# A change to a kernel

A Trainium2 kernel in raw Bass. Each change is traced through the code before it is run; then its result is given, and at the end why.

## The kernel

This version passes the check below. Parts that the changes do not touch are left out, as marked.

~~~python
from contextlib import ExitStack
import concourse.bass as bass
from concourse import mybir
ALU = mybir.AluOpType
ACT = mybir.ActivationFunctionType
AX = mybir.AxisListType
F32 = mybir.dt.float32
F32R = mybir.dt.float32r
BF16 = mybir.dt.bfloat16
I32 = mybir.dt.int32
U32 = mybir.dt.uint32
P = 128
ALPHA, LIMIT = 1.702, 7.0
NEG = -1.0e30
EXPONENT_BITS = 0x7F800000
FP8_LEAST_NORMAL = 2.0 ** -6
FP8_GRID = 1.5 * 2.0 ** 20
ROW_BIG = 1.0e6
def later(n, s, k, unroll, count):
    if isinstance(n, int) and n == count - 1:
        return None
    return n + 1, (s + 1) % unroll, k + (1 if s == unroll - 1 else 0)
def steps_peeled(eng, count, unroll, step):
    last = count // unroll - 1
    for n in range(2 * unroll):
        step(n, n % unroll, n // unroll)
    with eng.Fori(2, last) as k:
        for s in range(unroll):
            step(k * unroll + s, s, k)
    for s in range(unroll):
        step(last * unroll + s, s, last)
    return last
def ds(i, n=1):
    return bass.ds(i, n)
def wait_count(eng, semaphore, count):
    if not isinstance(count, int) or count > 0:
        eng.wait_ge(semaphore, count)
def wait_alone(eng, semaphore, count, passed, passed_count):
    eng.wait_ge(passed, passed_count)
    eng.wait_ge(semaphore, count)
def steps(eng, count, unroll, step):
    for n in range(2 * unroll):
        step(n, n % unroll, n // unroll)
    with eng.Fori(2, count // unroll) as k:
        for s in range(unroll):
            step(k * unroll + s, s, k)
def earlier(n, s, k, back, unroll):
    if isinstance(n, int) and n < back:
        return None
    return n - back, (s - back) % unroll, k - (1 if s < back else 0)
def adaln_ffn_kernel(nc, x, zx, zy, zr, kinds, router_w, gate_up_w, gate_up_b, down_w, down_b,
                     w1, b1, v, ffn_k, in_scale, k_scale, ffn_b, out):
    B, S, H = x.shape
    E = router_w.shape[1]
    I = down_w.shape[1]
    A = w1.shape[1]
    F = ffn_k.shape[1]
    GU = 2 * I
    TB = S // P
    NT = B * TB
    KH, KI = H // P, I // P
    assert B == E and H == I == F == 256 and TB == 4 and B % 2 == 0
    UNROLL = 4
    MOST = (2 * B * S - E) // P + E
    NB = -(-MOST // UNROLL) * UNROLL
    T = B * S
    GT = 8
    MW = 2 * S - P
    x_v = x.rearrange("b (t p) h -> b p t h", p=P)
    out_v = out.rearrange("b (t p) h -> b p t h", p=P)
    gate_up_v = gate_up_w.rearrange("e (k p) f -> e p k f", p=P)
    down_v = down_w.rearrange("e (k p) h -> e p k h", p=P)
    u_rows = nc.dram_tensor("u_rows", [T, H], F32).ap()
    y_rows = nc.dram_tensor("y_rows", [2 * T, H], F32).ap()
    u_v = u_rows.rearrange("(b t p) h -> b p t h", p=P, t=TB)
    y_v = y_rows.rearrange("(c b t p) h -> c b p t h", p=P, t=TB, b=B)
    score_rows = nc.dram_tensor("score_rows", [B, S], F32).ap()
    max_rows = nc.dram_tensor("max_rows", [B, S], F32).ap()
    with ExitStack() as ctx:
        def sem(name):
            return ctx.enter_context(nc.semaphore(name))
        def memory(scope):
            return lambda name, shape, dt=F32: scope.enter_context(nc.sbuf_tensor(name, shape, dt))
        bank = [ctx.enter_context(nc.psum_tensor(f"bank{i}", [P, 512], F32)) for i in range(8)]
        sb = memory(ctx)
        X = sb("X", [P, NT, H])
        tok_w = sb("tok_w", [P, 2, NT])
        ident = sb("ident", [P, P])
        with ExitStack() as ab:
            sb = memory(ab)
            gu_hi = sb("gu_hi", [P, E, KH, GU], F32R)
# ... lines 92 to 99 left out
            slot_dst = sb("slot_dst", [P, NB], U32)
            with ExitStack() as a:
                sb = memory(a)
                x_hi = sb("x_hi", [P, 2, TB, H], F32R)
# ... lines 104 to 153 left out
                blk_e = sb("blk_e", [1, NB])
            with ExitStack() as b_:
                sb = memory(b_)
                rows = sb("rows", [P, UNROLL, H])
# ... lines 158 to 189 left out
        row_max = sb("row_max", [B, S])
        with ExitStack() as c1:
            sb = memory(c1)
            picks = sb("picks", [P, 2, 2, TB, H])
# ... lines 194 to 202 left out
            k_grid = sb("k_grid", [P, KH, F])
        with ExitStack() as c2:
            sb = memory(c2)
            neg_max = sb("neg_max", [P, 2, S])
# ... lines 207 to 320 left out
        ZX, ZY, ZR, ZRN, SLOPE = range(5)
# ... lines 322 to 327 left out
        W_DMAS, BIAS_DMAS, PLACE_DMAS = 2, 2, 6
        MIDDLE, FIRST, LAST, BEFORE, AFTER = range(5)
        N_CONST_A = 8
        DIFF_STEPS = 14
        N_Z = 9
        C_DMAS = 6
        GROUPS = 2 * NT // GT
        block = ctx.enter_context(nc.Block())
        @block.sync
        def _(sp):
# ... lines 338 to 342 left out
            def load(n, s, k):
                wait_count(sp, x_hi_ready, n - 1)
                sp.dma_start(X[:, ds(n * TB, TB), 0:H],
                             x_v[ds(n)].rearrange("b p t h -> (b p) t h")).then_inc(x_loaded[s], 16)
                wait_count(sp, gu_used, n - 1)
                sp.dma_start(raw_gu[:, s], gate_up_v[ds(n)].rearrange("e p k f -> (e p) k f")).then_inc(w_loaded[s], 16)
                wait_count(sp, dn_used, n - 1)
                sp.dma_start(raw_dn[:, s], down_v[ds(n)].rearrange("e p k h -> (e p) k h")).then_inc(w_loaded[s], 16)
            steps(sp, B, 2, load)
            sp.wait_ge(bias_step, 5)
            for half in range(2):
# ... lines 354 to 366 left out
            def load_y(n, s, k):
                for c, used in enumerate((mix_step, mixed)):
                    wait_count(sp, used, n - 1)
                    sp.dma_start(picks[:, s, c],
                                 y_v[c, ds(n)].rearrange("b p t h -> (b p) t h")).then_inc(y_loaded[c][s], 16)
                if (last := earlier(n, s, k, 1, 2)) is not None:
                    keep(*last)
                if (last := earlier(n, s, k, 3, 2)) is not None:
                    keep_row(*last)
            def keep(n, s, k):
                sp.wait_ge(mixed, n + 1)
                sp.dma_start(X[:, ds(n * TB, TB), 0:H], mix[:, s]).then_inc(mixed_kept[s], 16)
            def keep_row(n, s, k):
                sp.wait_ge(row_ready, n + 1)
                sp.dma_start(score_rows[ds(n), :], score_row[0:1, s, :]).then_inc(row_stored[s], 16)
            steps(sp, B, 2, load_y)
            for dst, src in ((kind_i[:], kinds.rearrange("(b o) -> b o", o=1)),
                             (kind_row_i[:, 0, :], kinds.rearrange("(o b) -> o b", o=1)),
# ... lines 385 to 400 left out
            def spread_max(n, s, k):
                wait_count(sp, expo_ready, TB * (n - 1))
                sp.dma_start(neg_max[:, s, :],
                             max_rows[ds(n), :].rearrange("b s -> (b s)").partition_broadcast(P)).then_inc(max_loaded[s], 16)
            steps(sp, B, 2, spread_max)
        @block.gpsimd
        def _(pool):
# ... lines 408 to 432 left out
            def step_a(n, s, k):
                xn = X[:, ds(n * TB, TB), :]
                pool.wait_ge(x_hi_ready, n + 1)
                pool.tensor_tensor(x_lo[:, s], xn[:, :, 0:H], x_hi[:, s].bitcast(F32),
                                   ALU.subtract).then_inc(x_lo_ready, 1)
                wait_count(pool, flow_step, 2 * n)
                pool.tensor_tensor(pair[:, :, 1:H - 1], xn[:, :, 0:H - 2], xn[:, :, 2:H],
                                   ALU.add).then_inc(pair_ready, 1)
                pool.tensor_tensor(pair[:, :, 0:H:H - 1], xn[:, :, 1:H - 1:H - 3], xn[:, :, 1:H - 1:H - 3],
                                   ALU.add).then_inc(pair_ready, 1)
                pool.wait_ge(hi_ready, 2 * n + 2)
                pool.tensor_tensor(dn_lo[:, ds(n)].rearrange("p e k h -> p (e k) h"), raw_dn[:, s],
                                   dn_hi[:, ds(n)].bitcast(F32).rearrange("p e k h -> p (e k) h"),
                                   ALU.subtract).then_inc(dn_used, 1)
            steps(pool, B, 2, step_a)
            for g in range(GROUPS):
                pool.wait_ge(is_b_ready, 2 * g + 1)
# ... lines 450 to 454 left out
            for s in range(2):
                pool.wait_ge(u_kept[s], 16 * (B // 2))
            AHEAD = 2 * UNROLL
            for n in range(NB + AHEAD):
                if n < NB:
                    s = n % UNROLL
                    wait_count(pool, rowT_psum, n - UNROLL + 1)
                    pool.indirect_dma_start(
                        out=rows[:, s, :], out_offset=None, in_=u_rows,
                        in_offset=bass.IndirectOffsetOnAxis(ap=slot_src[:, n:n + 1], axis=0),
                    ).then_inc(rows_loaded[s], 16)
                m = n - AHEAD
                if m >= 0:
                    pool.wait_ge(outs_ready, m + 1)
                    pool.indirect_dma_start(
                        out=y_rows, out_offset=bass.IndirectOffsetOnAxis(ap=slot_dst[:, m:m + 1], axis=0),
                        in_=outs[:, m % UNROLL, :], in_offset=None, bounds_check=2 * T - 1,
                        oob_is_err=False).then_inc(outs_stored[m % UNROLL], 16)
            for s in range(UNROLL):
                pool.wait_ge(outs_stored[s], 16 * (NB // UNROLL))
            pool.memset(X_hi[:, :, H:H + 2].bitcast(F32), 1.0).then_inc(ends_set, 1)
            pool.memset(X_lo[:, :, H:H + 2].bitcast(F32), 0.0).then_inc(ends_set, 1)
            def x_low(n, s, k):
                pool.wait_ge(X_hi_ready, n + 1)
                pool.tensor_tensor(X_lo[:, ds(n * TB, TB), 0:H], mix[:, s],
                                   X_hi[:, ds(n * TB, TB), 0:H].bitcast(F32), ALU.subtract).then_inc(X_lo_ready, 1)
            steps(pool, B, 2, x_low)
            pool.memset(masks[:], 0.0).then_inc(tables, 1)
            pool.memset(ident_b[:], 0.0).then_inc(tables, 1)
            pool.iota(counts_i[:], [[P, TB]], base=1, channel_multiplier=1).then_inc(tables, 1)
            pool.wait_ge(tables, 3)
            for i, (op, sign) in enumerate(((ALU.is_ge, 1), (ALU.is_ge, -1), (ALU.not_equal, 1))):
                pool.affine_select(out=masks[:, i], in_=masks[:, i], compare_op=op, fill=NEG,
                                   base=sign * (P - S), pattern=[[sign, MW]],
                                   channel_multiplier=-sign).then_inc(tables, 1)
            pool.affine_select(out=ident_b[:], in_=ident_b[:], compare_op=ALU.not_equal, fill=1.0, base=0,
                               pattern=[[-1, P]], channel_multiplier=1).then_inc(tables, 1)
            def step_c(n, s, k):
                if (last := earlier(n, s, k, 3, 2)) is not None:
                    store(*last)
                pool.wait_ge(grid_ready, n + 1)
                pool.tensor_tensor(scaled[:], scaled[:], grid[:], ALU.add).then_inc(lifted, 1)
                pool.wait_ge(lifted, n + 1)
                wait_count(pool, quantT_psum, n)
                pool.tensor_tensor(quant[:], scaled[:], grid[:], ALU.subtract).then_inc(quant_ready, 1)
                if (last := earlier(n, s, k, 2, 2)) is not None:
                    add_up(*last)
            def add_up(n, s, k):
                pool.wait_ge(ffn_sum_ready, n + 1)
                if not (isinstance(n, int) and n < 2):
                    pool.wait_ge(result_stored[s], 16 * k)
                pool.tensor_tensor(result[:, s], X[:, ds(n * TB, TB), 0:H], ffn_sum[:],
                                   ALU.add).then_inc(result_ready, 1)
            def store(n, s, k):
                pool.wait_ge(result_ready, n + 1)
                pool.dma_start(out_v[ds(n)].rearrange("b p t h -> (b p) t h"),
                               result[:, s]).then_inc(result_stored[s], 16)
            steps(pool, B, 2, step_c)
            store(B - 3, 1, B // 2 - 2)
            add_up(B - 2, 0, B // 2 - 1)
            store(B - 2, 0, B // 2 - 1)
            add_up(B - 1, 1, B // 2 - 1)
            store(B - 1, 1, B // 2 - 1)
            for s in range(2):
                pool.wait_ge(result_stored[s], 16 * (B // 2))
        @block.scalar
        def _(a):
            def step_a(n, s, k):
                after, last = later(n, s, k, 2, B), earlier(n, s, k, 1, 2)
                if after is not None:
                    x_rounded(*after)
                if last is not None:
                    keep(*last)
                weights_rounded(n, s, k)
                if last is not None:
                    transposed(*last)
                if after is not None:
                    flow_begun(*after)
            def x_rounded(n, s, k):
                a.wait_ge(x_loaded[s], 16 * (k + 1))
                wait_count(a, lap_ready, 2 * (n - 1))
                a.activation(x_hi[:, s], X[:, ds(n * TB, TB), 0:H], ACT.Copy).then_inc(x_hi_ready, 1)
            def flow_begun(n, s, k):
                if not (isinstance(n, int) and n < 2):
                    a.wait_ge(u_kept[s], 16 * k)
                    a.wait_ge(uT_psum, 2 * n - 2)
                a.activation(flow[:, s], X[:, ds(n * TB, TB), 0:H], ACT.Identity, scale=zs[:, ZRN, ds(n)],
                             bias=zs[:, SLOPE, ds(n)]).then_inc(flow_ready, 1)
            def weights_rounded(n, s, k):
                a.wait_ge(w_loaded[s], 16 * W_DMAS * (k + 1))
                a.activation(gu_hi[:, ds(n)].rearrange("p e k (two i) -> p (e k) two i", two=2),
                             raw_gu[:, s].rearrange("p k (i two) -> p k two i", two=2), ACT.Copy).then_inc(hi_ready, 1)
                a.activation(dn_hi[:, ds(n)].rearrange("p e k h -> p (e k) h"), raw_dn[:, s],
                             ACT.Copy).then_inc(hi_ready, 1)
            def keep(n, s, k):
                a.wait_ge(u_ready, n + 1)
                a.dma_start(u_v[ds(n)].rearrange("b p t h -> (b p) t h"), flow[:, s]).then_inc(u_kept[s], 16)
            def transposed(n, s, k):
                wait_count(a, logits_psum, n)
                for half in range(KH):
                    a.wait_ge(uT_psum, 2 * n + half + 1)
                    a.activation(uT[:, half], uT_bank[half][:], ACT.Copy).then_inc(uT_ready, 1)
# ... lines 557 to 565 left out
            def rows_rounded(n, s, k):
                d = s % 2
                a.wait_ge(rowT_psum, n + 1)
                a.activation(rowT_hi[:, d], bank[2 + d][:, 0:KH * P].rearrange("p (k n) -> p k n", k=KH),
                             ACT.Copy).then_inc(rowT_hi_ready, 1)
            def step_b(n, s, k):
                if (last := earlier(n, s, k, 2, UNROLL)) is not None:
                    transposed_act(*last)
                if (after := later(n, s, k, UNROLL, NB)) is not None:
                    rows_rounded(*after)
                if (last := earlier(n, s, k, 3, UNROLL)) is not None:
                    finish_down(*last)
                activate(n, s, k)
            def activate(n, s, k):
                a.wait_ge(gate_ready, n + 1)
                a.activation(tanh[:, s % 2], gate[:, s % 2], ACT.Tanh, scale=ALPHA).then_inc(tanh_ready, 1)
            def transposed_act(n, s, k):
                a.wait_ge(actT_psum, n + 1)
                a.activation(actT_hi[:, s % 2],
                             bank[4 + s % 2][:, 0:KI * P].rearrange("p (k n) -> p k n", k=KI),
                             ACT.Copy).then_inc(actT_hi_ready, 1)
            def finish_down(n, s, k):
                a.wait_ge(down_psum, n + 1)
                if not (isinstance(n, int) and n < UNROLL):
                    a.wait_ge(outs_stored[s], 16 * k)
                a.activation(outs[:, s, :], bank[6 + s % 2][:, 0:H], ACT.Copy).then_inc(outs_ready, 1)
            rows_rounded(0, 0, 0)
            K = steps_peeled(a, NB, UNROLL, step_b)
# ... lines 594 to 596 left out
            transposed_act(NB - 1, UNROLL - 1, K)
            finish_down(NB - 1, UNROLL - 1, K)
            a.wait_ge(w1_loaded, 48)
            a.activation(w1_hi[:], w1_sb[:], ACT.Copy).then_inc(w1_split, 1)
            def scores_of(n, s, k):
                a.wait_ge(mixed, n + 1)
                a.activation(X_hi[:, ds(n * TB, TB), 0:H], mix[:, s], ACT.Copy).then_inc(X_hi_ready, 1)
                for half in range(KH):
                    a.wait_ge(xT_psum, 2 * n + half + 1)
                    a.activation(xT_hi[:, s, half], bank[2 * s + half][:], ACT.Copy).then_inc(xT_hi_ready, 1)
                if (last := earlier(n, s, k, 1, 2)) is not None:
                    hide(*last)
                if (last := earlier(n, s, k, 2, 2)) is not None:
                    copy_row(*last)
            def hide(n, s, k):
                a.wait_ge(hidden_psum, n + 1)
                a.activation(hidden[:, s], bank[4 + s][0:A, :], ACT.Tanh, bias=b1_sb[:, 0:1]).then_inc(hidden_ready, 1)
            def copy_row(n, s, k):
                a.wait_ge(score_psum, n + 1)
                if not (isinstance(n, int) and n < 2):
                    a.wait_ge(row_stored[s], 16 * k)
                a.activation(score_row[:, s, :], bank[6 + s][0:1, :], ACT.Copy).then_inc(row_ready, 1)
            K = steps_peeled(a, B, 2, scores_of)
            copy_row(B - 2, 0, K)
            hide(B - 1, 1, K)
            copy_row(B - 1, 1, K)
            a.wait_ge(col_psum, 1)
            a.activation(score_col[:], bank[0][:, 0:TB * B].rearrange("p (t b) -> p t b", b=B),
                         ACT.Copy).then_inc(col_ready, 1)
            a.wait_ge(col_ready, 1)
            def pool_of(n, s, k):
                for l in range(TB):
                    wait_count(a, probs_lo_ready, TB * n + l - 1)
                    a.wait_ge(expo_ready, TB * n + l + 1)
                    wait_count(a, pool_psum, TB * (n - 1))
                    a.activation(probs_hi[:, s, l], expo[:, l % 2], ACT.Exp, bias=score_col[:, l, ds(n)])
                    a.activation(probs[:, l % 2], expo[:, l % 2], ACT.Exp,
                                 bias=score_col[:, l, ds(n)]).then_inc(probs_ready, 1)
                if (last := earlier(n, s, k, 2, 2)) is not None:
                    finish(*last)
            def finish(n, s, k):
                a.wait_ge(quantT_psum, n + 1)
                wait_count(a, ffn_psum, 2 * n)
                a.activation(quantT[:], bank[4][:].bitcast(BF16).rearrange("p (k n) -> p k n", k=KH),
                             ACT.Copy).then_inc(quantT_ready, 1)
                wait_count(a, ffn_sum_ready, n)
                for g in range(2):
                    a.wait_ge(ffn_psum, 2 * n + g + 1)
                    a.activation(ffn[:, 2 * g:2 * g + 2, :], bank[5 + g][:].rearrange("p (t f) -> p t f", f=F),
                                 ACT.Copy, scale=scales[:, 2:3]).then_inc(ffn_ready, 1)
            steps(a, B, 2, pool_of)
            finish(B - 2, 0, 0)
            finish(B - 1, 1, 0)
        @block.tensor
        def _(pe):
            def step_a(n, s, k):
                if (last := earlier(n, s, k, 2, 2)) is not None:
                    route(*last)
                pe.wait_ge(x_lo_ready, n + 1)
                wait_count(pe, u_ready, n - 1)
                for g in range(2):
                    own = ((FIRST, MIDDLE), (MIDDLE, LAST))[g]
                    both, one, into, source = ((AFTER, BEFORE, 1, 0), (BEFORE, AFTER, 0, 3))[g]
                    pe.matmul(lap[s][g][:], diff[:, both], x_hi[:, s, 1:3, :], start=True, stop=False)
                    for half in (x_hi, x_lo):
                        pe.matmul(lap[s][g][:, into * H:(into + 1) * H], diff[:, one], half[:, s, source, :],
                                  start=False, stop=False)
                        for t in range(2):
                            pe.matmul(lap[s][g][:, t * H:(t + 1) * H], diff[:, own[t]], half[:, s, 2 * g + t, :],
                                      start=False, stop=False)
                    mm = pe.matmul(lap[s][g][:], diff[:, both], x_lo[:, s, 1:3, :], start=False, stop=True)
                    mm.then_inc(lap_ready, 1)
                if (last := earlier(n, s, k, 1, 2)) is not None:
                    u_transposed(*last)
            def u_transposed(n, s, k):
                pe.wait_ge(u_ready, n + 1)
                wait_count(pe, uT_ready, 2 * n)
                for half in range(KH):
                    for t in range(TB):
                        mm = pe.transpose(uT_bank[half][:, t * P:(t + 1) * P],
                                          flow[:, s, t, half * P:(half + 1) * P], ident[:])
                    mm.then_inc(uT_psum, 1)
            def route(n, s, k):
                wait_count(pe, logits_ready, n)
                pe.wait_ge(uT_ready, 2 * n + 2)
                for t in range(TB):
                    for half in range(KH):
                        mm = pe.matmul(logit_bank[:, t, :], uT[:, half, t * P:(t + 1) * P], router_sb[:, half, :],
                                       start=(half == 0), stop=(half == KH - 1))
                mm.then_inc(logits_psum, 1)
            pe.wait_ge(pool_const, N_CONST_A)
            pe.wait_ge(matrix_ready, 1)
            pe.wait_ge(router_loaded, 16)
            steps(pe, B, 2, step_a)
            route(B - 2, 0, 0)
            u_transposed(B - 1, 1, 0)
# ... lines 693 to 704 left out
            def rows_transposed(n, s, k):
                pe.wait_ge(rows_loaded[s], 16 * (k + 1))
                for half in range(KH):
                    mm = pe.transpose(bank[2 + s % 2][:, half * P:(half + 1) * P],
                                      rows[:, s, half * P:(half + 1) * P], ident[:])
                mm.then_inc(rowT_psum, 1)
            def split_product(acc, hi, lo, w_hi, w_lo, bias, expert, parts):
                pe.matmul(acc, ones2[:], bias, start=True, stop=False)
                for part in range(parts):
                    for left, right in ((hi, w_hi), (lo, w_hi), (hi, w_lo)):
                        mm = pe.matmul(acc, left[:, part, :],
                                       right[:, ds(expert), part, :].rearrange("p e f -> p (e f)"),
                                       start=False, stop=(part == parts - 1 and right is w_lo))
                return mm
            def gate_up(n, s, k, expert):
                d = s % 2
                pe.wait_ge(rowT_lo_ready, n + 1)
                split_product(bank[d][:], rowT_hi[:, d], rowT_lo[:, d], gu_hi, gu_lo,
                              gu_bias[:, :, ds(expert), :].rearrange("r two e i -> r two (e i)"), expert, KH).then_inc(gu_psum, 1)
            def act_transposed(n, s, k):
                d = s % 2
                pe.wait_ge(act_ready, n + 1)
                for half in range(KI):
                    mm = pe.transpose(bank[4 + d][:, half * P:(half + 1) * P],
                                      act[:, d, half * P:(half + 1) * P], ident[:])
                mm.then_inc(actT_psum, 1)
            def down(n, s, k, expert):
                d = s % 2
                pe.wait_ge(actT_lo_ready, n + 1)
                split_product(bank[6 + d][:, 0:H], actT_hi[:, d], actT_lo[:, d], dn_hi, dn_lo,
                              dn_bias[:, ds(expert), :].rearrange("r e h -> r (e h)"), expert, KI).then_inc(down_psum, 1)
            def expert_of(n):
                return pe.value_load(block_expert[0:1, ds(n)], min_val=0, max_val=E - 1)
            def step_b(n, s, k):
                expert = expert_of(n)
                if (last := earlier(n, s, k, 3, UNROLL)) is not None:
                    down(*last, expert_of(last[0]))
                if (last := earlier(n, s, k, 2, UNROLL)) is not None:
                    act_transposed(*last)
                if (after := later(n, s, k, UNROLL, NB)) is not None:
                    rows_transposed(*after)
                gate_up(n, s, k, expert)
# ... lines 747 to 750 left out
            K = steps_peeled(pe, NB, UNROLL, step_b)
# ... lines 752 to 755 left out
            down(NB - 1, UNROLL - 1, K, expert_of(NB - 1))
            def x_transposed(n, s, k):
                pe.wait_ge(mixed, n + 1)
                for half in range(KH):
                    for t in range(TB):
                        mm = pe.transpose(bank[2 * s + half][:, t * P:(t + 1) * P],
                                          mix[:, s, t, half * P:(half + 1) * P], ident[:])
                    mm.then_inc(xT_psum, 1)
            def hide(n, s, k):
                wait_count(pe, hidden_ready, n)
                pe.wait_ge(xT_lo_ready, 2 * n + 2)
                for half in range(KH):
                    for left, right in ((w1_hi, xT_hi), (w1_hi, xT_lo), (w1_lo, xT_hi)):
                        mm = pe.matmul(bank[4 + s][0:A, :], left[:, half, :], right[:, s, half, :],
                                       start=(half == 0 and left is w1_hi and right is xT_hi),
                                       stop=(half == KH - 1 and left is w1_lo))
                mm.then_inc(hidden_psum, 1)
            def score(n, s, k):
                pe.matmul(bank[6 + s][0:1, :], v_sb[:], hidden[:, s], start=True, stop=True).then_inc(score_psum, 1)
            def scores_of(n, s, k):
                x_transposed(n, s, k)
                if (last := earlier(n, s, k, 1, 2)) is not None:
                    hide(*last)
                if (last := earlier(n, s, k, 2, 2)) is not None:
                    score(*last)
            pe.wait_ge(outs_ready, NB)
            pe.wait_ge(w1_split, 2)
            steps(pe, B, 2, scores_of)
            hide(B - 1, 1, 0)
            score(B - 2, 0, 0)
            pe.wait_ge(hidden_ready, B)
            score(B - 1, 1, 0)
            pe.wait_ge(scores_loaded, 16)
            pe.wait_ge(row_ready, B)
            for t in range(TB):
                mm = pe.transpose(bank[0][:, t * B:(t + 1) * B], scores[:, t * P:(t + 1) * P], ident[0:B, 0:B])
            mm.then_inc(col_psum, 1)
            def pool_of(n, s, k):
                if (last := earlier(n, s, k, 2, 2)) is not None:
                    feed_forward(*last)
                pe.wait_ge(probs_lo_ready, TB * (n + 1))
                for j in range(TB):
                    wait_count(pe, pooled_ready, TB * (n - 1) + j + 1)
                    for l in range(TB):
                        for left, right in ((probs_hi, X_hi), (probs_lo, X_hi), (probs_hi, X_lo)):
                            mm = pe.matmul(bank[j][:, 0:H + 2], left[:, s, l, j * P:(j + 1) * P],
                                           right[:, ds(n * TB + l), :].rearrange("p t h -> p (t h)"),
                                           start=(l == 0 and left is probs_hi and right is X_hi),
                                           stop=(l == TB - 1 and right is X_lo))
                    mm.then_inc(pool_psum, 1)
                if (last := earlier(n, s, k, 1, 2)) is not None:
                    quant_transposed(*last)
            def quant_transposed(n, s, k):
                pe.wait_ge(quant_ready, n + 1)
                wait_count(pe, quantT_ready, n)
                qT = bank[4][:].bitcast(BF16)
                for half in range(KH):
                    for t in range(TB):
                        mm = pe.transpose(qT[:, half * S + t * P:half * S + (t + 1) * P],
                                          quant[:, t, half * P:(half + 1) * P], ident_b[:])
                mm.then_inc(quantT_psum, 1)
            def feed_forward(n, s, k):
                pe.wait_ge(quantT_ready, n + 1)
                wait_count(pe, ffn_ready, 2 * n)
                for t in range(TB):
                    for half in range(KH):
                        mm = pe.matmul(bank[5 + t // 2][:, (t % 2) * F:(t % 2 + 1) * F],
                                       quantT[:, half, t * P:(t + 1) * P], k_quant[:, half, :],
                                       start=(half == 0), stop=(half == KH - 1))
                    if t % 2:
                        mm.then_inc(ffn_psum, 1)
            pe.wait_ge(X_lo_ready, B)
            pe.wait_ge(ends_set, 2)
            pe.wait_ge(col_ready, 1)
            pe.wait_ge(table_step, 6)
            pe.wait_ge(tables, 7)
            steps(pe, B, 2, pool_of)
            feed_forward(B - 2, 0, 0)
            quant_transposed(B - 1, 1, 0)
            feed_forward(B - 1, 1, 0)
        @block.vector
        def _(dve):
            dve.wait_ge(z_loaded, 48)
            dve.tensor_scalar(zs[:, ZRN, :], zs[:, ZR, :], -1.0, None, ALU.mult).then_inc(z_step, 1)
            dve.scalar_tensor_tensor(out=zs[:, SLOPE, :], in0=zs[:, ZX, :], scalar=-2.0, in1=zs[:, ZR, :],
                                     op0=ALU.mult, op1=ALU.add).then_inc(z_step, 1)
            dve.wait_ge(pool_const, 6)
            dve.tensor_copy(row_f[:], row_i[:]).then_inc(z_step, 1)
            dve.tensor_copy(expert_f[:], column_i[:, 0:E]).then_inc(z_step, 1)
            dve.tensor_copy(blk_f[:], blk_i[:]).then_inc(z_step, 1)
            dve.wait_ge(z_step, 5)
            dve.tensor_scalar(row_one[:], row_f[:], 1.0, None, ALU.add).then_inc(z_step, 1)
            dve.tensor_copy(column[:], column_i[:]).then_inc(z_step, 1)
            dve.tensor_copy(tile_no[:], slot_i[:, 2].rearrange("p c t -> p (c t)")).then_inc(z_step, 1)
            dve.memset(ones2[:].bitcast(F32), 1.0).then_inc(z_step, 1)
            dve.wait_ge(z_step, N_Z)
            dve.wait_ge(diff_step, DIFF_STEPS)
            dve.tensor_copy(diff[:], diff_f).then_inc(matrix_ready, 1)
            dve.wait_ge(pool_const, N_CONST_A)
            dve.wait_ge(bias_loaded, 16 * BIAS_DMAS)
            dve.tensor_scalar(raw_gb[:, 1:E * GU // P:2], raw_gb[:, 1:E * GU // P:2], 1.0, None,
                              ALU.add).then_inc(bias_step, 1)
            dve.tensor_copy(flat_db[:, 0, :], raw_db[:]).then_inc(bias_step, 1)
            dve.wait_ge(bias_step, 2)
            mixed_gb = raw_gb[:].rearrange("p (i two) -> p two i", two=2)
            flat = lambda i: flat_gb[:, i, :].rearrange("p (two i) -> p two i", two=2)
            dve.tensor_copy(flat(0), mixed_gb).then_inc(bias_step, 1)
            dve.tensor_tensor(flat_db[:, 1, :], raw_db[:], flat_db[:, 0, :].bitcast(F32),
                              ALU.subtract).then_inc(bias_step, 1)
            dve.wait_ge(bias_step, 4)
            dve.tensor_tensor(flat(1), mixed_gb, flat(0).bitcast(F32), ALU.subtract).then_inc(bias_step, 1)
            def step_a(n, s, k):
                u = flow[:, s]
                dve.wait_ge(flow_ready, n + 1)
                dve.tensor_tensor(u, u, X[:, ds(n * TB, TB), 0:H], ALU.mult).then_inc(flow_step, 1)
                dve.wait_ge(pair_ready, 2 * n + 2)
                dve.wait_ge(flow_step, 2 * n + 1)
                dve.scalar_tensor_tensor(out=u, in0=pair[:], scalar=zs[:, ZX, ds(n)], in1=u, op0=ALU.mult,
                                         op1=ALU.add).then_inc(flow_step, 1)
                dve.wait_ge(flow_step, 2 * n + 2)
                dve.wait_ge(lap_ready, 2 * n + 2)
                for g in range(2):
                    ug = u[:, 2 * g:2 * g + 2, :]
                    op = dve.scalar_tensor_tensor(out=ug, in0=lap[s][g][:].rearrange("p (t h) -> p t h", h=H),
                                                  scalar=zs[:, ZY, ds(n)], in1=ug, op0=ALU.mult, op1=ALU.add)
                op.then_inc(u_ready, 1)
                dve.wait_ge(hi_ready, 2 * n + 2)
                dve.tensor_tensor(gu_lo[:, ds(n)].rearrange("p e k (two i) -> p (e k) two i", two=2),
                                  raw_gu[:, s].rearrange("p k (i two) -> p k two i", two=2),
                                  gu_hi[:, ds(n)].bitcast(F32).rearrange("p e k (two i) -> p (e k) two i", two=2),
                                  ALU.subtract).then_inc(gu_used, 1)
                if (last := earlier(n, s, k, 2, 2)) is not None:
                    best_two(*last)
            def best_two(n, s, k):
# ... lines 890 to 902 left out
            K = steps_peeled(dve, B, 2, step_a)
# ... lines 904 to 906 left out
            def then(instruction):
                done[0] += 1
                instruction.then_inc(route_step, 1)
                dve.wait_ge(route_step, done[0])
# ... lines 911 to 924 left out
            COUNT, PADDED, END, FILLED, ONE = range(5)
# ... lines 926 to 969 left out
            NUMBER, OUTSIDE, SECOND, ROW = range(4)
# ... lines 971 to 987 left out
            def rows_low(n, s, k):
                d = s % 2
                dve.wait_ge(rowT_hi_ready, n + 1)
                dve.tensor_tensor(rowT_lo[:, d], bank[2 + d][:, 0:KH * P].rearrange("p (k n) -> p k n", k=KH),
                                  rowT_hi[:, d].bitcast(F32), ALU.subtract).then_inc(rowT_lo_ready, 1)
            def step_b(n, s, k):
                if (last := earlier(n, s, k, 2, UNROLL)) is not None:
                    act_low(*last)
                if (after := later(n, s, k, UNROLL, NB)) is not None:
                    rows_low(*after)
                if (last := earlier(n, s, k, 1, UNROLL)) is not None:
                    activated(*last)
                clip(n, s, k)
            def clip(n, s, k):
                d = s % 2
                dve.wait_ge(gu_psum, n + 1)
                dve.tensor_scalar(gate[:, d], bank[d][:, 0:I], LIMIT, 0.5, ALU.min,
                                  ALU.mult).then_inc(gate_ready, 1)
                dve.tensor_scalar(up[:, d], bank[d][:, I:GU], LIMIT + 1.0, 1.0 - LIMIT, ALU.min,
                                  ALU.max).then_inc(up_ready, 1)
                dve.wait_ge(up_ready, n + 1)
                dve.tensor_tensor(glu[:, d], gate[:, d], up[:, d], ALU.mult).then_inc(glu_ready, 1)
            def activated(n, s, k):
                d = s % 2
                dve.wait_ge(tanh_ready, n + 1)
                dve.wait_ge(glu_ready, n + 1)
                dve.scalar_tensor_tensor(out=act[:, d], in0=tanh[:, d], scalar=1.0, in1=glu[:, d],
                                         op0=ALU.add, op1=ALU.mult).then_inc(act_ready, 1)
            def act_low(n, s, k):
                d = s % 2
                dve.wait_ge(actT_hi_ready, n + 1)
                dve.tensor_tensor(actT_lo[:, d], bank[4 + d][:, 0:KI * P].rearrange("p (k n) -> p k n", k=KI),
                                  actT_hi[:, d].bitcast(F32), ALU.subtract).then_inc(actT_lo_ready, 1)
            rows_low(0, 0, 0)
            K = steps_peeled(dve, NB, UNROLL, step_b)
# ... lines 1023 to 1027 left out
            def mix_of(n, s, k):
# ... lines 1029 to 1031 left out
                for c in range(2):
                    dve.wait_ge(y_loaded[c][s], 16 * (k + 1))
                    for t in range(TB):
                        last_sum = X[:, ds(n * TB + t), 0:H].rearrange("p t h -> p (t h)") if c == 0 else mix[:, s, t, :]
                        op = dve.scalar_tensor_tensor(out=mix[:, s, t, :], in0=picks[:, s, c, t, :],
                                                      scalar=tok_w[:, c, ds(n * TB + t)], in1=last_sum,
# ... lines 1038 to 1041 left out
                op.then_inc(mixed, 1)
                if (last := earlier(n, s, k, 1, 2)) is not None:
                    xT_low(*last)
            def xT_low(n, s, k):
                for half in range(KH):
                    dve.wait_ge(xT_hi_ready, 2 * n + half + 1)
                    dve.tensor_tensor(xT_lo[:, s, half], bank[2 * s + half][:],
                                      xT_hi[:, s, half].bitcast(F32), ALU.subtract).then_inc(xT_lo_ready, 1)
            steps(dve, B, 2, mix_of)
            xT_low(B - 1, 1, B // 2 - 1)
            tdone = [0]
            def table(instruction):
                tdone[0] += 1
                instruction.then_inc(table_step, 1)
                dve.wait_ge(table_step, tdone[0])
# ... lines 1057 to 1083 left out
            def stat(instruction):
                mdone[0] += 1
                instruction.then_inc(max_step, 1)
                dve.wait_ge(max_step, mdone[0])
            dve.wait_ge(scores_loaded, 16)
            LOWEST = -3.0e38
# ... lines 1090 to 1092 left out
            dve.tensor_tensor(around[:, 1:S - 1], from_left[:, 0:S - 2], from_right[:, 2:S], ALU.max)
            dve.tensor_copy(around[:, 0:1], from_right[:, 1:2])
            dve.tensor_copy(around[:, S - 1:S], from_left[:, S - 2:S - 1])
            stat(dve.tensor_scalar(row_max[:], from_left[:], kind_of[:, 1:2], None, ALU.add))
            stat(dve.scalar_tensor_tensor(out=row_max[:], in0=from_right[:], scalar=kind_of[:, 2:3],
                                          in1=row_max[:], op0=ALU.add, op1=ALU.max))
            stat(dve.scalar_tensor_tensor(out=row_max[:], in0=around[:], scalar=kind_of[:, 3:4],
                                          in1=row_max[:], op0=ALU.add, op1=ALU.max))
            dve.tensor_scalar(row_max[:], row_max[:], -1.0, None, ALU.mult).then_inc(max_ready, 1)
            def exponent(n, s, k, kind, l):
                lo = S - P - P * l
                wait_count(dve, probs_ready, TB * n + l - 1)
                dve.tensor_tensor(expo[:, l % 2], neg_max[:, s, :],
                                  masks[:, ds(kind), lo:lo + S].rearrange("p m s -> p (m s)"),
                                  ALU.add).then_inc(expo_ready, 1)
            def probs_low(n, s, l):
                dve.wait_ge(probs_ready, TB * n + l + 1)
                dve.tensor_tensor(probs_lo[:, s, l], probs[:, l % 2], probs_hi[:, s, l].bitcast(F32),
                                  ALU.subtract).then_inc(probs_lo_ready, 1)
            def scale_up(n, s, k):
                dve.wait_ge(pooled_ready, TB * (n + 1))
                wait_count(dve, quant_ready, n)
                dve.tensor_scalar(scaled[:], pooled[:], scales[:, 3:4], None,
                                  ALU.mult).then_inc(scaled_ready, 1)
            def exponent_bits(n, s, k):
                dve.wait_ge(scaled_ready, n + 1)
                dve.tensor_scalar(grid[:].bitcast(I32), scaled[:].bitcast(I32), EXPONENT_BITS, None,
                                  ALU.bitwise_and).then_inc(bits_ready, 1)
            def rounding(n, s, k):
                dve.wait_ge(bits_ready, n + 1)
                dve.tensor_scalar(grid[:], grid[:], FP8_LEAST_NORMAL, FP8_GRID, ALU.max,
                                  ALU.mult).then_inc(grid_ready, 1)
            def step_c(n, s, k, after):
                between = [[], [], [], []]
                if (last := earlier(n, s, k, 1, 2)) is not None:
                    between[0] = [(scale_up, last)]
                    between[1] = [(exponent_bits, last)]
                    between[2] = [(rounding, last)]
                if (last := earlier(n, s, k, 2, 2)) is not None:
                    between[3] = [(add_bias, last)]
                if after is not None:
                    kind = dve.value_load(kind_row_i[0:1, 1, ds(after[0])], min_val=0, max_val=2)
                    dve.wait_ge(max_loaded[after[1]], 16 * (after[2] + 1))
                    exponent(*after, kind, 0)
                for l in range(TB):
                    if after is not None and l + 1 < TB:
                        exponent(*after, kind, l + 1)
                    for what, batch in between[l]:
                        what(*batch)
                    if after is not None:
                        probs_low(after[0], after[1], l)
                pooled_rows(n, s, k)
            def pooled_rows(n, s, k):
                kind = dve.value_load(kind_row_i[0:1, 1, ds(n)], min_val=0, max_val=2)
                for j in range(TB):
                    dve.wait_ge(pool_psum, TB * n + j + 1)
                    op = dve.reciprocal(norm[:, j:j + 1], bank[j][:, H:H + 1])
                op.then_inc(norm_ready, 1)
                dve.wait_ge(norm_ready, n + 1)
                for j in range(TB):
                    dve.tensor_scalar(pooled[:, j, :], bank[j][:, 0:H], norm[:, j:j + 1],
                                      counts[:, ds(kind), j], ALU.mult, ALU.mult).then_inc(pooled_ready, 1)
            def add_bias(n, s, k):
                dve.wait_ge(ffn_ready, 2 * n + 2)
                wait_count(dve, result_ready, n)
                dve.tensor_tensor(ffn_sum[:], ffn[:], bias_f[:].unsqueeze(1).broadcast_to([P, TB, F]),
                                  ALU.add).then_inc(ffn_sum_ready, 1)
            kind = dve.value_load(kind_row_i[0:1, 1, ds(0)], min_val=0, max_val=2)
            dve.wait_ge(max_loaded[0], 16)
            exponent(0, 0, 0, kind, 0)
            for l in range(TB):
                if l + 1 < TB:
                    exponent(0, 0, 0, kind, l + 1)
                probs_low(0, 0, l)
            K = steps_peeled(dve, B, 2, lambda n, s, k: step_c(n, s, k, later(n, s, k, 2, B)))
            for what in (scale_up, exponent_bits, rounding):
                what(B - 1, 1, K)
            add_bias(B - 2, 0, K)
            add_bias(B - 1, 1, K)
_INS = ["x", "condB_zX", "condB_zY", "condB_zR", "itok_B_0_2", "L0_ffn_router_weight", "L0_ffn_gate_up_proj",
        "L0_ffn_gate_up_proj_bias", "L0_ffn_down_proj", "L0_ffn_down_proj_bias", "L1_cond_W1", "L1_cond_b1",
        "L1_cond_v", "L1_ffn_kernel", "L1_ffn_input_scale", "L1_ffn_kernel_scale", "L1_ffn_bias"]
def kernel(**inputs):
    import numpy as np
    import concourse.bacc as bacc
    from concourse.bass_utils import run_bass_kernel_spmd
    nc = bacc.Bacc("TRN2", target_bir_lowering=False, num_devices=1)
    arrays, args = {}, []
    for name in _INS:
        a = np.ascontiguousarray(inputs[name])
        arrays[f"in_{name}"] = a
        args.append(nc.dram_tensor(f"in_{name}", a.shape, mybir.dt.from_np(a.dtype), kind="ExternalInput").ap())
    args.append(nc.dram_tensor("out_0", inputs["x"].shape, F32, kind="ExternalOutput").ap())
    adaln_ffn_kernel(nc, *args)
    r = run_bass_kernel_spmd(nc, [arrays], core_ids=[0])
    return r.results[0]["out_0"]
~~~

## The check

Each version is built for the chip and then run in the instruction-level simulator with its race detector on. The run must end, and the outputs must be finite and agree with the reference within bounds. A version can fail by a data race, a semaphore race, a deadlock, NaN or inf, wrong values, a read of memory that it has not written, or a refusal by the build. The simulator fills memory that was never written with NaN and refuses most reads of bytes that still belong to an earlier tile.

## Change 1, to the kernel above

~~~diff
--- before.py
+++ after.py
@@ -490,15 +490,14 @@
             pool.affine_select(out=ident_b[:], in_=ident_b[:], compare_op=ALU.not_equal, fill=1.0, base=0,
                                pattern=[[-1, P]], channel_multiplier=1).then_inc(tables, 1)
             def step_c(n, s, k):
-                if (last := earlier(n, s, k, 3, 2)) is not None:
-                    store(*last)
                 pool.wait_ge(grid_ready, n + 1)
                 pool.tensor_tensor(scaled[:], scaled[:], grid[:], ALU.add).then_inc(lifted, 1)
                 pool.wait_ge(lifted, n + 1)
                 wait_count(pool, quantT_psum, n)
                 pool.tensor_tensor(quant[:], scaled[:], grid[:], ALU.subtract).then_inc(quant_ready, 1)
-                if (last := earlier(n, s, k, 2, 2)) is not None:
+                if (last := earlier(n, s, k, 3, 2)) is not None:
                     add_up(*last)
+                    store(*last)
             def add_up(n, s, k):
                 pool.wait_ge(ffn_sum_ready, n + 1)
                 if not (isinstance(n, int) and n < 2):
@@ -510,11 +509,9 @@
                 pool.dma_start(out_v[ds(n)].rearrange("b p t h -> (b p) t h"),
                                result[:, s]).then_inc(result_stored[s], 16)
             steps(pool, B, 2, step_c)
-            store(B - 3, 1, B // 2 - 2)
-            add_up(B - 2, 0, B // 2 - 1)
-            store(B - 2, 0, B // 2 - 1)
-            add_up(B - 1, 1, B // 2 - 1)
-            store(B - 1, 1, B // 2 - 1)
+            for n in range(B - 3, B):
+                add_up(n, n % 2, n // 2)
+                store(n, n % 2, n // 2)
             for s in range(2):
                 pool.wait_ge(result_stored[s], 16 * (B // 2))
         @block.scalar
@@ -632,7 +629,7 @@
                     a.activation(probs_hi[:, s, l], expo[:, l % 2], ACT.Exp, bias=score_col[:, l, ds(n)])
                     a.activation(probs[:, l % 2], expo[:, l % 2], ACT.Exp,
                                  bias=score_col[:, l, ds(n)]).then_inc(probs_ready, 1)
-                if (last := earlier(n, s, k, 2, 2)) is not None:
+                if (last := earlier(n, s, k, 3, 2)) is not None:
                     finish(*last)
             def finish(n, s, k):
                 a.wait_ge(quantT_psum, n + 1)
@@ -645,8 +642,8 @@
                     a.activation(ffn[:, 2 * g:2 * g + 2, :], bank[5 + g][:].rearrange("p (t f) -> p t f", f=F),
                                  ACT.Copy, scale=scales[:, 2:3]).then_inc(ffn_ready, 1)
             steps(a, B, 2, pool_of)
-            finish(B - 2, 0, 0)
-            finish(B - 1, 1, 0)
+            for n in range(B - 3, B):
+                finish(n, n % 2, 0)
         @block.tensor
         def _(pe):
             def step_a(n, s, k):
@@ -791,7 +788,7 @@
                 mm = pe.transpose(bank[0][:, t * B:(t + 1) * B], scores[:, t * P:(t + 1) * P], ident[0:B, 0:B])
             mm.then_inc(col_psum, 1)
             def pool_of(n, s, k):
-                if (last := earlier(n, s, k, 2, 2)) is not None:
+                if (last := earlier(n, s, k, 3, 2)) is not None:
                     feed_forward(*last)
                 pe.wait_ge(probs_lo_ready, TB * (n + 1))
                 for j in range(TB):
@@ -803,7 +800,7 @@
                                            start=(l == 0 and left is probs_hi and right is X_hi),
                                            stop=(l == TB - 1 and right is X_lo))
                     mm.then_inc(pool_psum, 1)
-                if (last := earlier(n, s, k, 1, 2)) is not None:
+                if (last := earlier(n, s, k, 2, 2)) is not None:
                     quant_transposed(*last)
             def quant_transposed(n, s, k):
                 pe.wait_ge(quant_ready, n + 1)
@@ -830,9 +827,10 @@
             pe.wait_ge(table_step, 6)
             pe.wait_ge(tables, 7)
             steps(pe, B, 2, pool_of)
-            feed_forward(B - 2, 0, 0)
-            quant_transposed(B - 1, 1, 0)
-            feed_forward(B - 1, 1, 0)
+            feed_forward(B - 3, 1, 0)
+            for n in (B - 2, B - 1):
+                quant_transposed(n, n % 2, 0)
+                feed_forward(n, n % 2, 0)
         @block.vector
         def _(dve):
             dve.wait_ge(z_loaded, 48)
@@ -1128,7 +1126,7 @@
                     between[0] = [(scale_up, last)]
                     between[1] = [(exponent_bits, last)]
                     between[2] = [(rounding, last)]
-                if (last := earlier(n, s, k, 2, 2)) is not None:
+                if (last := earlier(n, s, k, 3, 2)) is not None:
                     between[3] = [(add_bias, last)]
                 if after is not None:
                     kind = dve.value_load(kind_row_i[0:1, 1, ds(after[0])], min_val=0, max_val=2)
@@ -1167,8 +1165,8 @@
             K = steps_peeled(dve, B, 2, lambda n, s, k: step_c(n, s, k, later(n, s, k, 2, B)))
             for what in (scale_up, exponent_bits, rounding):
                 what(B - 1, 1, K)
-            add_bias(B - 2, 0, K)
-            add_bias(B - 1, 1, K)
+            for n in range(B - 3, B):
+                add_bias(n, n % 2, K)
 _INS = ["x", "condB_zX", "condB_zY", "condB_zR", "itok_B_0_2", "L0_ffn_router_weight", "L0_ffn_gate_up_proj",
         "L0_ffn_gate_up_proj_bias", "L0_ffn_down_proj", "L0_ffn_down_proj_bias", "L1_cond_W1", "L1_cond_b1",
         "L1_cond_v", "L1_ffn_kernel", "L1_ffn_input_scale", "L1_ffn_kernel_scale", "L1_ffn_bias"]
~~~

### Trace

1. The diff, hunk by hunk.
   - Pool `step_c`: `store` leaves the head. `add_up` goes from back 2 to back 3, with `store` right behind it. Touches `result`, `ffn_sum`, `result_ready`, `result_stored`, `out`.
   - Pool tail: a loop over B-3, B-2, B-1 with `add_up` and `store`.
   - ACT `pool_of`: `finish` at back 3. Touches `quantT`, `ffn`, bank 4, banks 5 and 6.
   - ACT tail: three `finish` calls.
   - PE `pool_of`: `feed_forward` at back 3.
   - PE `pool_of`: `quant_transposed` at back 2.
   - PE tail: `feed_forward(B-3)`, then transpose and product for B-2 and B-1.
   - DVE `step_c`: `add_bias` at back 3.
   - DVE tail: three `add_bias` calls.
   No new buffer, shape, operand or semaphore appears.

2. Coverage of batches. With n from 0 to B-1, back 3 handles 0..B-4 in the loop and the tails handle B-3..B-1. That holds on Pool, ACT, DVE and for `feed_forward`. `quant_transposed` at back 2 handles 0..B-3, then the tail handles B-2 and B-1. Each batch is served once, in ascending order on every engine, so the increment totals match the waits.

3. Can `quant` be overwritten before PE reads it? Pool waits `wait_count(pool, quantT_psum, n)` before writing `quant` for n, so transposes 0..n-1 are complete. That transpose now sits at the end of PE step n+1. Is there a cycle? DVE step n+1 runs `scale_up(n)`, which waits `quant_ready` ≥ n, that is, quant(n-1). Pool needs `quantT_psum` ≥ n-1 for it, given by `quant_transposed(n-2)` in PE step n. PE step n needs probabilities of batch n (DVE step n-1) and `pooled_ready` up to 4n (DVE step n-1). All lie earlier than DVE step n+1, so no cycle arises here.

4. Bank 4 and `quantT`. `quant_transposed(n-2)` waits `quantT_ready` ≥ n-2, reached by ACT `finish(n-3)` in ACT step n. That `finish` waits `quantT_psum` ≥ n-2 (PE step n-1) and `ffn_psum` ≥ 2(n-3), from `feed_forward(n-4)` in PE step n-1. Both precede. The bank 4 write is thus behind the ACT read, and `quantT` is rewritten only after the earlier product ended. The PSUM collision that the Trainium skill describes for two engines on one bank and quadrant does not occur on bank 4.

5. Banks 5 and 6, `ffn`, `ffn_sum`. PE step n opens with `feed_forward(n-3)`, waiting `quantT_ready` ≥ n-2. ACT posts this in step n after exponentials whose `expo` came from DVE step n-1, and before its own waits on `ffn_psum`. `ffn_ready` ≥ 2(n-3) comes from ACT step n-1. ACT's `wait_count(a, ffn_sum_ready, n)` with n-3 needs `add_bias(n-4)`, DVE step n-1, behind nothing later. So the chain moves.

6. Does DVE block on Pool? `add_bias(m)` in DVE step m+3 waits `result_ready` ≥ m, which is `add_up(m-1)`, in Pool step m+2. Pool step m+2 waits `grid_ready` ≥ m+3, produced by `rounding(m+2)` in `between[2]` of DVE step m+3, ahead of `between[3]`. It also waits `quantT_psum` ≥ m+2, from `quant_transposed(m+1)` in PE step m+3; its needs are `quant_ready` ≥ m+2 (Pool step m+1) and `quantT_ready` ≥ m+1 (ACT step m+3). Those can be met. In this respect the new distance is consistent, provided `add_up` itself passes its own wait.

7. The wait inside `add_up`: `pool.wait_ge(result_stored[s], 16 * k)`, skipped only when `isinstance(n, int) and n < 2`. It relies on k being the round of batch n, so that 16k counts the stores of slot s before this one. The value comes from `earlier`: `return n - back, (s - back) % unroll, k - (1 if s < back else 0)`. Does this give the right k at back 3 with unroll 2?
   - s=1: n = 2k+1, batch 2k-2, slot (1-3)%2 = 0, returned round k-1. The true round is k-1. Right.
   - s=0: n = 2k, batch 2k-3, slot (0-3)%2 = 1, returned round k-1. But 2k-3 = 2(k-2)+1, so the true round is k-2. The value is one too large.
   At back 2, the old distance, both s give k-1, the true round.

8. Trips by hand on Pool. Peeled n=0, 1, 2: `earlier` returns None. Peeled n=3 (s=1, k=1): batch 0, an int below 2, wait skipped; `store(0)` adds 16 to `result_stored[0]`. Then `Fori(2, B // 2)`, k=2, s=0: n is the expression k*2+0, so batch 1 is not an int and the wait is emitted: `result_stored[1]` ≥ 16*(k-1) = 16. The only increments of `result_stored[1]` are the stores of odd batches. The first is `store(1)`, which follows `add_up(1)` on the same engine. Its value is 0 here, so Pool waits for its own later DMA. A middle trip would behave alike: k=5, s=0, batch 7 would want 64 with only batches 1, 3, 5 stored, 48.

9. Does the `Fori` body run at all? B is not printed as a number. `steps_peeled(a, B, 2, ...)` runs steps 0..3, then the last round `B // 2 - 1`, and the passing code relies on each batch once. So B is at least 6, and `Fori(2, B // 2)` has at least the trip k=2. Where the wait is emitted, it is reached on every schedule.

10. Do the other moved calls use the wrong k? `finish`, `feed_forward`, `quant_transposed` and `add_bias` never read k. The existing `keep_row` at back 3 on SP ignores k too, and the old `store` at back 3 did as well. Only `add_up` is exposed. In the Pool tail k is n // 2, correct for `add_up`.

11. Spread of the halt. `result_ready` stays at 1. Pool never reaches quant(5), and DVE `add_bias(2)` in step 5 wants `result_ready` ≥ 2, so DVE stops too; PE and ACT starve after it. The final stores never occur.

12. Weighing. Steps 3 to 6 found buffers and banks ordered, so no race is expected before the halt. The certain fault is the round off by one from `earlier(n, s, k, 3, 2)` at s=0, which makes `add_up(1)` wait on the store issued after it. The forecast is a deadlock on the first trip of Pool's last loop.

Verdict before the run: it deadlocks (chance of passing: 3 in 100).

### Result

The version deadlocked.

~~~text
DeadlockException: Deadlock detected!
simulate(): machine quiescent with 7 timeline(s) still parked — deadlock:
  Core 0: PL waits for an instruction of its own.
  The program has branches, so an instruction said to be still to come may never run.
  Core 0: PL is stuck at I-6166 (FusedRegOps, just before kernel.py:505): result_stored1 (Sem216) is 0 and must be >= 16. PL I-1206 (DMACopy, kernel.py:509) would add 16, but comes 3 instructions after this wait, on the same engine; 2 more instructions would add to it.
  Core 0: SP is stuck at I-6131 (EventSemaphore): barrier_Pool_Activation_PE_DVE_SP_release (Sem97) is 0 and must be >= 1. PL I-6134 (EventSemaphore) would add 4, but comes 29 instructions after I-6166, where PL is stuck.
  Core 0: DVE is stuck at I-5890 (TensorTensor, kernel.py:1156): result_ready (Sem214) is 1 and must be >= 2. PL I-1190 (TensorTensor, kernel.py:505) would add 1, but comes 1 instruction after I-6166, where PL is stuck; 4 more instructions would add to it.
  Core 0: ACT is stuck at I-1803 (RegisterAlu, just before kernel.py:642): ffn_sum_ready (Sem213) is 2 and must be >= 3. DVE I-5784 (TensorTensor, kernel.py:1156) adds 1 on each pass of its loop, and DVE is stuck in that loop at I-5890; 6 more instructions would add to it.
  Core 0: PE is stuck at I-6327 (FusedRegOps, just before kernel.py:798): probs_lo_ready (Sem200) is 27 and must be >= 28. DVE I-5759 (TensorTensor, kernel.py:1108) adds 1 on each pass of its loop, and DVE is stuck in that loop at I-5890; 11 more instructions would add to it.
~~~

## Trying a fix

Steps 7 and 8 found it: Pool at kernel.py:505 wants `result_stored1` ≥ 16 and holds 0, while its DMACopy, line 509, comes 3 instructions later. A repair can make `earlier` step back by whole rounds, two when s=0, back 3, unroll 2; mending it there serves every caller.

~~~diff
--- before.py
+++ after.py
@@ -48,5 +48,5 @@
     if isinstance(n, int) and n < back:
         return None
-    return n - back, (s - back) % unroll, k - (1 if s < back else 0)
+    return n - back, (s - back) % unroll, k - (back - s + unroll - 1) // unroll
 def adaln_ffn_kernel(nc, x, zx, zy, zr, kinds, router_w, gate_up_w, gate_up_b, down_w, down_b,
                      w1, b1, v, ffn_k, in_scale, k_scale, ffn_b, out):
~~~

Batch 1 now waits for 0, batch 3 for 16, batch 2 for 16, which are the stores already issued from each slot. Where back is at most unroll, the new expression returns the old round. New is a register-held wait count of 0 on the first trip. The tails of PE, ACT, DVE and Pool, followed by their counts, resolve in order; a hidden race in left-out lines remains a small risk. Chance of passing: 91 in 100.

The patched version passed the check.

The run confirms that the repaired round lets Pool pass and that nothing behind the halt fails the check, the new wait for 0 on batch 1 included; the patched version was not run on a chip. The patch cures the fault, adds no order beyond what the slots need and keeps all of change 1. Passing `add_up` a corrected k in `step_c` would also mend it, leaving `earlier` wrong at that distance.

## Why change 1 failed

The rule comes from the code: `earlier` must return the round of the earlier batch, because `add_up` waits for `16 * k` on `result_stored[s]`. The old expression steps back at most one round.

Before the change `add_up` ran at back 2, where k-1 is right for both s, and `store` at back 3 never reads k.

A chip would hang too: the code makes Pool's wait depend on a DMA issued after it.

The trace in hindsight. Step 7 decided it, by showing that the returned round is one too large for s=0, and step 8 carried it to the first `Fori` trip.

The result settles step 9: the loop body is entered. It also confirms step 11. ACT waits in `finish(3)` for `ffn_sum_ready` 3, which `add_bias(2)` would post. PE's 27 against 28 is 24 plus three `probs_low` of batch 6, since `between[3]` stops DVE before the fourth.

Step 5 is inexact where it puts the post of `quantT_ready` before the waits of `finish` on `ffn_psum`. That holds for the waits in the `g` loop only: `wait_count(a, ffn_psum, 2 * n)` comes before the post. As step 4 has it, `feed_forward(n-4)` in PE step n-1 meets that wait, so the conclusion of step 5 stands.

The order of banks and buffers in steps 3 to 6 was not tested past this halt in the failing version; the patched version keeps those distances and passed.

To carry over. When a pipelined call moves to a distance greater than the unroll, recompute the round that the index helper returns for every s, and compare it with the semaphore counts built from that round. Do this above all where the wait is skipped for the first integer batches and emitted inside the loop.
